# Vision transformer block with patch embedding, attention and low-rank-modified GELU MLP

A Trainium2 kernel in raw Bass, and a series of changes to it. Each change is traced through the code, then its result is given.

The kernel embeds image patches, applies a norm and masked attention with a residual, then a second norm and a GELU hidden layer with token-derived low-rank terms, in two halves of eight images split into groups of three, three and two. PE runs matmuls and transposes into eight PSUM banks that many stages reuse, while ACT and DVE copy the banks to SBUF, take exponentials, gelus and norm statistics, and split operands into high and low parts. GPSIMD computes the reciprocal square roots and some factor copies, and the sync queue moves data, including a round trip of attention outputs through a DRAM scratch tensor. Each engine has its own instruction stream, and only counting semaphores order the engines. The wait tables in functions such as `attend`, `project` and `hidden_high` guard each new use of a bank against the bank's earlier readers.

## The inputs

The reference program's inputs, by name, type and shape:

~~~text
x: float32 [16, 3, 96, 96]
cls_tok: float32 [1, 1, 256]
L0_tok_W: float32 [256, 768]
L0_tok_b: float32 [256]
L0_tok_cls_token: float32 [1, 1, 256]
L0_tok_pos_embedding: float32 [1, 37, 256]
L0_attn_wq: float32 [256, 256]
L0_attn_wk: float32 [256, 256]
L0_attn_wv: float32 [256, 256]
L0_attn_wo: float32 [256, 256]
L0_ffn_W1: float32 [1024, 256]
L0_ffn_b1: float32 [1024]
L0_ffn_W2: float32 [256, 1024]
L0_ffn_b2: float32 [256]
L0_ffn_scale: float32 []
~~~

## The kernel

This version passes the check below. Parts that the changes do not touch are left out, as marked.

~~~python
from contextlib import ExitStack
import numpy as np
import concourse.bass as bass
from concourse import mybir
F32 = mybir.dt.float32
F32R = mybir.dt.float32r
ALU = mybir.AluOpType
ACT = mybir.ActivationFunctionType
P = 128
B, CH, IMG, PATCH = 16, 3, 96, 16
NPATCH = (IMG // PATCH) ** 2
S = NPATCH + 2
D = 256
KD = CH * PATCH * PATCH
HID = 1024
EPS = 1e-5
KC, DC, HC = KD // P, D // P, HID // P
HALVES = 2
HB = B // HALVES
HT = HB * S
GROUP_IMAGES = (3, 3, 2)
GH = len(GROUP_IMAGES)
NG = HALVES * GH
GT = max(GROUP_IMAGES) * S
BLOCKS = (P, P, HT - 2 * P)
RANK = 4
PIECES = 3
PK = KC // PIECES
NROWS = 3 + 1 + NPATCH
LO_ROWS = 64
BANK = 512
WARM = 10
OFF_BLOCK = 1e30
C_ID = 0
C_ATT = C_ID + P
C_PM = C_ATT + 3
C_GM = C_PM + HB
C_IM = C_GM + HB
C_SE = C_IM + RANK
C_SP = C_SE + 1
C_IND = C_SP + 1
NCONST = C_IND + GT
def constants():
# ... lines 44 to 55 left out
    for t in range(GT):
        s = t % S
        for row in ([0] if s == 0 else [1, 3] if s == 1 else [2, 2 + s]):
            c[row, C_IND + t] = 1.0
            c[LO_ROWS + row, C_IND + t] = 1.0
    return c
def images_of(g):
    return sum(GROUP_IMAGES[:g % GH]), GROUP_IMAGES[g % GH]
def span(g):
    b0, nb = images_of(g)
    return slice(b0 * S, (b0 + nb) * S), nb * S
def build(nc, x_t, w_t, rows, consts, wq, wk, wv_t, wo_t, w1_t, w2_t, b1_t, b2_t, scale, out_t):
    ctx = ExitStack()
    with ctx:
        def sb(name, shape, dt=F32):
            return ctx.enter_context(nc.sbuf_tensor(name, shape, dt))
        def sem(name):
            return ctx.enter_context(nc.semaphore(name))
        scratch = nc.dram_tensor("scratch", [B, D, S], F32, kind="Internal").ap()
# ... lines 75 to 96 left out
        scale_sb = sb("scale_sb", [P, 1])
        warm = sb("warm", [1, 2])
        warm_in = sb("warm_in", [P, P])
        expo = sb("expo", [GT, 1])
        h = sb("h", [GT, NG, D])
        xn = sb("xn", [GT, NG, D])
        stats = sb("stats", [GT, 4, GH, 6])
        mv = sb("mv", [GT, 4, GH, 2])
# ... lines 105 to 108 left out
        tT = sb("tT", [P, HALVES, DC, HT])
        v = sb("v", [GT, NG, D])
        sc = sb("sc", [GT, NG, GT])
        pr = sb("pr", [GT, NG, GT])
        negmax = sb("negmax", [GT, NG])
        rsum = sb("rsum", [GT, NG])
        rinv = sb("rinv", [GT, NG])
        pT = sb("pT", [GT, NG, GT])
        oT = sb("oT", [P, HALVES, HB, DC, S])
        o2T = sb("o2T", [P, HALVES, DC, HT])
        h2 = sb("h2", [GT, NG, D])
        h2T = xT
        x2T = w[:, :, :].rearrange("p k d -> p (k d)")[:, 0:HALVES * DC * HT].rearrange(
# ... lines 122 to 136 left out
        outT = tT
        xr_flat = xr[:, :, :, :].rearrange("p h k t -> p (h k t)")
        xh_flat = x_hi[:, :, :, :].rearrange("p h k t -> p (h k t)")
        o2 = [flat[:, HC * HT:HC * HT + len(BLOCKS) * D].rearrange("p (o d) -> p o d", d=D)
              for flat in (xr_flat, xh_flat.bitcast(F32))]
        gr = xr_flat[:, 0:HC * HT].rearrange("p (k t) -> p k t", k=HC)
        g_hi = xh_flat[:, 0:HC * HT].rearrange("p (k t) -> p k t", k=HC)
        g_lo = x_lo[:, :, :, :].rearrange("p h k t -> p (h k t)")[:, 0:HC * HT].rearrange("p (k t) -> p k t", k=HC)
        bank = [ctx.enter_context(nc.psum_tensor(f"bank{i}", [P, BANK], F32)) for i in range(8)]
        def tok_bank(g):
            return bank[g % GH]
        def xT_bank(half, c):
            return bank[((3, 4), (1, 2))[half][c]]
        def t_bank(half, c):
            return bank[((5, 6), (3, 4))[half][c]]
        def v_bank(g):
            return bank[(7, 0, 6, 5, 0, 7)[g]]
        def score_bank(g):
            return bank[(3, 4, 5, 1, 2, 6)[g]]
        pT_bank = score_bank
        def oT_bank(g):
            return bank[(7, 0, 6, 5, 3, 4)[g]]
        def o2T_bank(half, c):
            return bank[((3, 4), (2, 6))[half][c]]
        def y_bank(g):
            return bank[(0, 7, 5, 2, 6, 0)[g]]
        def hid_bank(k):
            return bank[(1, 3, 4, 5)[k % 4]]
        def x2T_bank(half, c):
            return bank[((2, 6), (0, 7))[half][c]]
        end_bank = (bank[2], bank[6])
        even_bank, odd_bank = bank[0], bank[7]
        ld_w = [sem(f"ld_tok_w{i}") for i in range(PIECES)]
        ld_x = [sem(f"ld_x{i}") for i in range(HALVES * PIECES)]
        ld_w0 = [sem(f"ld_first_w{k}") for k in range(PK)]
        ld_x0 = [sem(f"ld_first_x{k}") for k in range(PK)]
        ld_rows, ld_con, ld_qk, ld_wv, ld_wo = sem("ld_rows"), sem("ld_con"), sem("ld_qk"), sem("ld_wv"), sem("ld_wo")
        ld_w1, ld_w2, ld_vec = sem("ld_hid_w"), sem("ld_out_w"), sem("ld_vec")
        st_o = [sem(f"st_o{i}") for i in range(HALVES)]
        ld_o = [sem(f"ld_o{i}") for i in range(HALVES)]
        st_out = sem("st_out")
        whi_done, wlo_done, xhi_done, xlo_done = sem("whi_done"), sem("wlo_done"), sem("xhi_done"), sem("xlo_done")
        rows_done, w1hi_done, w1lo_done, w2hi_done, w2lo_done = (
            sem("rows_done"), sem("w1hi_done"), sem("w1lo_done"), sem("w2hi_done"), sem("w2lo_done"))
        pe_tok, pe_amat, pe_xT, pe_T, pe_v, pe_s, pe_pT, pe_oT, pe_o2T, pe_y = (
            sem(n) for n in ("pe_tok", "pe_amat", "pe_xT", "pe_T", "pe_v", "pe_s", "pe_pT", "pe_oT", "pe_o2T", "pe_y"))
        pe_x2T, pe_h2T, pe_p, pe_ev, pe_e4, pe_f1, pe_g, pe_out, pe_f2 = (
            sem(n) for n in ("pe_x2T", "pe_h2T", "pe_p", "pe_ev", "pe_e4", "pe_f1", "pe_g", "pe_out", "pe_f2"))
        h_ready, var_ready, rstd_ready, xn_ready, amat_ready, xT_first, xT_second, tT_ready, v_ready = (
            sem(n) for n in ("h_ready", "var_ready", "rstd_ready", "xn_ready", "amat_ready", "xT_first", "xT_second",
                             "tT_ready", "v_ready"))
        sc_ready, exp_ready, pr_ready, pT_ready, oT_ready, o2T_ready, h2_ready = (
            sem(n) for n in ("sc_ready", "exp_ready", "pr_ready", "pT_ready", "oT_ready", "o2T_ready", "h2_ready"))
        x2T_first, x2T_second, x2hi_first, x2hi_second, x2lo_ready, h2T_ready, phi_ready, pm_ready, ev_ready, odd1_ready, even1_ready, even2_ready, odd2_ready, e4_ready, gelu_ready, gs_ready, gm_ready, out_ready = (
            sem(n) for n in ("x2T_first", "x2T_second", "x2hi_first", "x2hi_second", "x2lo_ready", "h2T_ready", "phi_ready", "pm_ready", "ev_ready",
                             "odd1_ready", "even1_ready", "even2_ready", "odd2_ready", "e4_ready",
                             "gelu_ready", "gs_ready", "gm_ready", "out_ready"))
        init_done, dve_chain, warm_ready = sem("init_done"), sem("dve_chain"), sem("warm_ready")
        def factors(half, first, c):
            return x2T[:, half, c, :].rearrange("p (b s) -> p s b", s=S)[:, first:first + 2 * RANK - 1:2, :]
        def inner(t):
            return t.unsqueeze(2).to_broadcast([P, RANK, 4, HB])
        def outer(t):
            return t.unsqueeze(1).to_broadcast([P, RANK, RANK, HB])
        def four(t):
            return t.rearrange("p (i r b) -> p i r b", i=RANK, b=HB)
        block = ctx.enter_context(nc.Block())
        @block.sync
        def _(sync):
# ... lines 206 to 223 left out
            sync.dma_start(w2[:, :, :], w2_t).then_inc(ld_w2, 16)
            sync.dma_start(b1_sb[:, :], b1_t).then_inc(ld_vec, 16)
            sync.dma_start(b2_sb[:, :], b2_t).then_inc(ld_vec, 16)
            sync.dma_start(scale_sb[:, :], scale.to_broadcast([P, 1])).then_inc(ld_vec, 16)
            for half in range(HALVES):
                for n, (b0, b1) in enumerate(((0, sum(GROUP_IMAGES[:2])), (sum(GROUP_IMAGES[:2]), HB))):
                    sync.wait_ge(oT_ready, GH * half + n + 2)
                    sync.dma_start(scratch[HB * half + b0:HB * half + b1, :, :]
                                   .rearrange("b (c p) q -> p (b c) q", c=DC),
# ... lines 233 to 245 left out
        def _(pool):
            nc.gpsimd.memset(expo[:, :], -0.5).then_inc(init_done, 1)
            nc.gpsimd.memset(warm_in[:, :], 0.0).then_inc(warm_ready, 1)
            pool.wait_ge(init_done, 1)
            def powers(n):
                for i in range(GH):
                    t = span(i)[1]
                    pool.wait_ge(var_ready, GH * n + i + 1)
                    nc.gpsimd.tensor_tensor(rstd[0:t, n, i:i + 1], ve[0:t, n, i:i + 1], expo[0:t, 0:1],
                                            ALU.pow).then_inc(rstd_ready, 1)
            for n in range(3):
                powers(n)
            def second_factors(half):
                pool.wait_ge(x2T_first, half + 1)
                pool.wait_ge(x2T_second, half + 1)
                for c in range(DC):
                    nc.gpsimd.tensor_copy(four(even2[:, half, c, :]), outer(factors(half, 9, c))).then_inc(even2_ready, 1)
                for c in range(DC):
                    nc.gpsimd.tensor_copy(odd2[:, half, c, :].rearrange("p (i b) -> p i b", i=RANK),
                                          factors(half, 10, c)).then_inc(odd2_ready, 1)
# ... lines 266 to 269 left out
        def _(act):
            act.wait_ge(init_done, 1)
            nc.scalar.activation(warm[0:1, 0:1], expo[0:1, 0:1], ACT.Exp)
            def x_high(i):
                act.wait_ge(ld_x[i], 16)
                half, k = i // PIECES, slice(PK * (i % PIECES), PK * (i % PIECES + 1))
                nc.scalar.copy(x_hi[:, half, k, :], xr[:, half, k, :]).then_inc(xhi_done, 1)
            def w_high(i):
                for landed in (ld_w0 if i == 0 else ld_w[i:i + 1]):
                    act.wait_ge(landed, 16)
                k = slice(PK * i, PK * (i + 1))
                nc.scalar.copy(w_hi[:, k, :], w[:, k, :]).then_inc(whi_done, 1)
            def h_rows(g):
                n = span(g)[1]
                act.wait_ge(pe_tok, g + 1)
                nc.scalar.copy(h[0:n, g, :], tok_bank(g)[0:n, 0:D]).then_inc(h_ready, 1)
            def move_xT(half):
                act.wait_ge(pe_xT, DC * half + 1)
                nc.scalar.copy(xT[:, half, 0, :], xT_bank(half, 0)[:, 0:HT]).then_inc(xT_first, 1)
            def move_v(g):
                n = span(g)[1]
                act.wait_ge(pe_v, g + 1)
                nc.scalar.copy(v[0:n, g, :], v_bank(g)[0:n, 0:D]).then_inc(v_ready, 1)
            def exps(g):
                n = span(g)[1]
                act.wait_ge(sc_ready, g + 1)
                nc.scalar.activation(pr[0:n, g, 0:n], sc[0:n, g, 0:n], ACT.Exp, bias=negmax[0:n, g:g + 1],
                                     scale=-1.0, accum_out=rsum[0:n, g:g + 1]).then_inc(exp_ready, 1)
            def move_oT(g):
                b0, nb = images_of(g)
                act.wait_ge(pe_oT, g + 1)
                nc.scalar.copy(oT[:, g // GH, b0:b0 + nb, :, :], oT_bank(g)[:, 0:DC * nb * S]
                               .rearrange("p (c b q) -> p b c q", c=DC, b=nb))\
                    .then_inc(oT_ready, 1)
            def move_o2T(half, c):
                act.wait_ge(pe_o2T, DC * half + c + 1)
                nc.scalar.copy(o2T[:, half, c, :], o2T_bank(half, c)[:, 0:HT]).then_inc(o2T_ready, 1)
            def move_x2T(half):
                act.wait_ge(pe_x2T, DC * half + 1)
                nc.scalar.copy(x2_hi[:, half, 0, :], x2T_bank(half, 0)[:, 0:HT]).then_inc(x2hi_first, 1)
                nc.scalar.copy(x2T[:, half, 0, :], x2T_bank(half, 0)[:, 0:HT]).then_inc(x2T_first, 1)
            def first_factors(half):
                act.wait_ge(x2T_first, half + 1)
                act.wait_ge(x2T_second, half + 1)
                if half:
                    act.wait_ge(pe_p, half)
                    act.wait_ge(pe_ev, half)
                for c in range(DC):
                    nc.scalar.copy(four(even1[:, c, :]), inner(factors(half, 1, c))).then_inc(even1_ready, 1)
                for c in range(DC):
                    nc.scalar.copy(four(odd1[:, c, :]), inner(factors(half, 2, c))).then_inc(odd1_ready, 1)
            def move_h2T(half):
                for c in range(DC):
                    act.wait_ge(pe_h2T, DC * half + c + 1)
                    nc.scalar.copy(h2T[:, half, c, :], end_bank[c][:, 0:HT]).then_inc(h2T_ready, 1)
            def p_high(half):
                act.wait_ge(pe_p, half + 1)
                if half:
                    act.wait_ge(pm_ready, half)
                nc.scalar.copy(p_hi[:, :], odd_bank[:, 0:HT]).then_inc(phi_ready, 1)
            def gelus(half, ks):
                for k in ks:
                    act.wait_ge(pe_f1, HC * half + k + 1)
                    if half:
                        act.wait_ge(pe_g, 1)
                    nc.scalar.activation(gr[:, k, :], hid_bank(k)[:, 0:HT], ACT.Gelu,
                                         bias=b1_sb[:, k:k + 1]).then_inc(gelu_ready, 1)
            def w1_high(c):
                act.wait_ge(ld_w1, 16)
                nc.scalar.copy(w1_hi[:, c, :], w1[:, c, :]).then_inc(w1hi_done, 1)
            def w2_high(c):
                act.wait_ge(ld_w2, 16)
                k = slice(4 * c, 4 * c + 4)
                nc.scalar.copy(w2_hi[:, k, :], w2[:, k, :]).then_inc(w2hi_done, 1)
            for i in range(1, PIECES):
                w_high(i)
                x_high(i)
            w_high(0)
            for g in range(GH):
                x_high(PIECES + g)
                h_rows(g)
            act.wait_ge(pe_amat, 1)
            nc.scalar.mul(amat[:, :, :].rearrange("p c d -> p (c d)"), bank[5][:, :], -0.25).then_inc(amat_ready, 1)
            move_xT(0)
            h_rows(3)
            w1_high(0)
            w1_high(1)
            w2_high(0)
            move_v(0)
            for g in range(GH):
                exps(g)
            w2_high(1)
            h_rows(4)
            h_rows(5)
            move_v(1)
            move_oT(0)
            move_v(2)
            move_oT(1)
            move_xT(1)
            move_oT(2)
            move_v(3)
            for g in range(GH, NG):
                exps(g)
            move_v(4)
            move_v(5)
            move_o2T(0, 0)
            nc.scalar.activation(warm[0:1, 1:2], expo[0:1, 0:1], ACT.Gelu)
            for g in range(GH, NG):
                move_oT(g)
            move_x2T(0)
            first_factors(0)
            p_high(0)
            move_o2T(1, 0)
            act.wait_ge(ld_vec, 48)
            gelus(0, range(6))
            move_h2T(0)
            gelus(0, range(6, 7))
            move_h2T(1)
            gelus(0, range(7, HC))
            move_x2T(1)
            first_factors(1)
            p_high(1)
            gelus(1, range(HC))
        @block.vector
        def _(dve):
            chained = [0]
            def then(instruction):
                chained[0] += 1
                instruction.then_inc(dve_chain, 1)
                dve.wait_ge(dve_chain, chained[0])
            def w_low(i):
                k = slice(PK * i, PK * (i + 1))
                for landed in (ld_w0 if i == 0 else ld_w[i:i + 1]):
                    dve.wait_ge(landed, 16)
                dve.wait_ge(whi_done, i if i else PIECES)
                nc.vector.tensor_tensor(w_lo[:, k, :], w[:, k, :], w_hi[:, k, :], ALU.subtract).then_inc(wlo_done, 1)
            def x_low(i):
                half, k = i // PIECES, slice(PK * (i % PIECES), PK * (i % PIECES + 1))
                dve.wait_ge(ld_x[i], 16)
                dve.wait_ge(xhi_done, i)
                nc.vector.tensor_tensor(x_lo[:, half, k, :], xr[:, half, k, :], x_hi[:, half, k, :],
                                        ALU.subtract).then_inc(xlo_done, 1)
            def norm_begin(n, rows_, ready, g):
                t, i = span(g)[1], g % GH
                dve.wait_ge(ready, g + 1)
                nc.vector.bn_stats(stats[0:t, n, i, :], rows_[0:t, g, :]).then_inc(dve_chain, 1)
                chained[0] += 1
                return chained[0]
            def norm_end(n, g, stats_written):
                t, i = span(g)[1], g % GH
                dve.wait_ge(dve_chain, stats_written)
                then(nc.vector.bn_aggr(mv[0:t, n, i, :], stats[0:t, n, i, :]))
                nc.vector.tensor_scalar(ve[0:t, n, i:i + 1], mv[0:t, n, i, 1:2], EPS, None, ALU.add)\
                    .then_inc(var_ready, 1)
            def norm_stats(n, rows_, ready, g):
                norm_end(n, g, norm_begin(n, rows_, ready, g))
            def norm_rows(n, rows_, g):
                t, i = span(g)[1], g % GH
                dve.wait_ge(rstd_ready, GH * n + i + 1)
                if n >= HALVES:
                    dve.wait_ge(pe_xT, DC * (n - 1))
                nc.vector.tensor_scalar(xn[0:t, g, :], rows_[0:t, g, :], mv[0:t, n, i, 0:1], rstd[0:t, n, i:i + 1],
                                        ALU.subtract, ALU.mult).then_inc(xn_ready, 1)
            def move_xT(half):
                dve.wait_ge(pe_xT, DC * half + DC)
                nc.vector.tensor_copy(xT[:, half, 1, :], xT_bank(half, 1)[:, 0:HT]).then_inc(xT_second, 1)
            def move_o2T(half, c):
                dve.wait_ge(pe_o2T, DC * half + c + 1)
                nc.vector.tensor_copy(o2T[:, half, c, :], o2T_bank(half, c)[:, 0:HT]).then_inc(o2T_ready, 1)
            def move_T(half):
                for c in range(DC):
                    dve.wait_ge(pe_T, DC * half + c + 1)
                    nc.vector.tensor_copy(tT[:, half, c, :], t_bank(half, c)[:, 0:HT]).then_inc(tT_ready, 1)
            def masked_max(g):
                nb = images_of(g)[1]
                n = nb * S
                dve.wait_ge(pe_s, g + 1)
                nc.vector.tensor_tensor_reduce(
                    out=sc[0:n, g, 0:n].rearrange("p (b k) -> p b k", k=S),
                    in0=score_bank(g)[0:n, 0:n].rearrange("p (b k) -> p b k", k=S),
                    in1=con[0:n, C_ATT:C_ATT + nb].unsqueeze(2).to_broadcast([n, nb, S]),
                    scale=1.0, scalar=3e38, op0=ALU.add, op1=ALU.min,
                    accum_out=negmax[0:n, g:g + 1]).then_inc(sc_ready, 1)
            def softmax_end(g):
                n = span(g)[1]
                dve.wait_ge(exp_ready, g + 1)
                then(nc.vector.reciprocal(rinv[0:n, g:g + 1], rsum[0:n, g:g + 1]))
                nc.vector.tensor_scalar(pr[0:n, g, 0:n], pr[0:n, g, 0:n], rinv[0:n, g:g + 1], None,
                                        ALU.mult).then_inc(pr_ready, 1)
            def move_pT(g):
                n = span(g)[1]
                dve.wait_ge(pe_pT, g + 1)
                nc.vector.tensor_copy(pT[0:n, g, 0:n], pT_bank(g)[0:n, 0:n]).then_inc(pT_ready, 1)
            def residual(g):
                n = span(g)[1]
                dve.wait_ge(pe_y, g + 1)
                nc.vector.tensor_tensor(h2[0:n, g, :], y_bank(g)[0:n, 0:D], h[0:n, g, :], ALU.add)\
                    .then_inc(h2_ready, 1)
            def second_norm(half):
                begun = None
                for g in range(GH * half, GH * (half + 1)):
                    residual(g)
                    if begun is not None:
                        norm_end(2 + half, g - 1, begun)
                    begun = norm_begin(2 + half, h2, h2_ready, g)
                    if g > GH * half:
                        norm_rows(2 + half, h2, g - 1)
                norm_end(2 + half, g, begun)
                norm_rows(2 + half, h2, g)
            def second_T(half):
                dve.wait_ge(pe_x2T, DC * half + DC)
                nc.vector.tensor_copy(x2_hi[:, half, 1, :], x2T_bank(half, 1)[:, 0:HT]).then_inc(x2hi_second, 1)
                nc.vector.tensor_copy(x2T[:, half, 1, :], x2T_bank(half, 1)[:, 0:HT]).then_inc(x2T_second, 1)
            def x2_low(half):
                for c in range(DC):
                    dve.wait_ge((x2T_first, x2T_second)[c], half + 1)
                    nc.vector.tensor_tensor(x2_lo[:, half, c, :], x2T[:, half, c, :], x2_hi[:, half, c, :],
                                            ALU.subtract).then_inc(x2lo_ready, 1)
            def factors_ready(half):
                dve.wait_ge(pe_ev, half + 1)
                then(nc.vector.tensor_scalar(ev_raw[:, :], even_bank[:, 0:D], scale_sb[:, 0:1], None, ALU.mult))
                then(nc.vector.tensor_copy(ev_hi[:, :], ev_raw[:, :]))
                nc.vector.scalar_tensor_tensor(out=ev[:, half, :], in0=ev_raw[:, :],
                                               scalar=con[:, C_SE:C_SE + 1], in1=ev_hi[:, :],
                                               op0=ALU.mult, op1=ALU.subtract).then_inc(ev_ready, 1)
            def second_even(half):
                dve.wait_ge(pe_e4, half + 1)
                for j in range(RANK):
                    rows_ = slice(32 * j, 32 * (j + 1))
                    last = nc.vector.tensor_tensor(
                        e4[rows_, half, :].rearrange("p (i o) -> p i o", i=RANK),
                        even_bank[rows_, j:D:RANK].unsqueeze(1).to_broadcast([32, RANK, D // RANK]),
                        con[rows_, C_IM:C_IM + RANK].unsqueeze(2).to_broadcast([32, RANK, D // RANK]), ALU.mult)
                last.then_inc(e4_ready, 1)
            def projection_parts(half):
                dve.wait_ge(phi_ready, half + 1)
                then(nc.vector.scalar_tensor_tensor(out=p_part[:, :], in0=odd_bank[:, 0:HT],
                                                    scalar=con[:, C_SP:C_SP + 1], in1=p_hi[:, :],
                                                    op0=ALU.mult, op1=ALU.subtract))
                nc.vector.tensor_tensor(
                    pm[:, half, :].rearrange("p (b s) -> p b s", s=S),
                    p_part[:, :].rearrange("p (b s) -> p b s", s=S),
                    con[:, C_PM:C_PM + HB].unsqueeze(2).to_broadcast([P, HB, S]), ALU.mult).then_inc(pm_ready, 1)
            def split_g(half, ks):
                for k in ks:
                    dve.wait_ge(gelu_ready, HC * half + k + 1)
                    if half:
                        dve.wait_ge(pe_out, 1)
                    then(nc.vector.tensor_copy(g_hi[:, k, :], gr[:, k, :]))
                    nc.vector.tensor_tensor(g_lo[:, k, :], gr[:, k, :], g_hi[:, k, :], ALU.subtract)\
                        .then_inc(gs_ready, 1)
            def mask_g(half):
                dve.wait_ge(pe_g, half + 1)
                nc.vector.scalar_tensor_tensor(
                    out=gm[:, half, :].rearrange("p (b s) -> p b s", s=S),
                    in0=odd_bank[:, 0:HT].rearrange("p (b s) -> p b s", s=S), scalar=scale_sb[:, 0:1],
                    in1=con[:, C_GM:C_GM + HB].unsqueeze(2).to_broadcast([P, HB, S]),
                    op0=ALU.mult, op1=ALU.mult).then_inc(gm_ready, 1)
            def finish(half):
                for c in range(DC):
                    dve.wait_ge(pe_f2, DC * half + c + 1)
                    dve.wait_ge(h2T_ready, DC * half + c + 1)
                    nc.vector.scalar_tensor_tensor(out=outT[:, half, c, :], in0=end_bank[c][:, 0:HT],
                                                   scalar=b2_sb[:, c:c + 1], in1=h2T[:, half, c, :],
                                                   op0=ALU.add, op1=ALU.add).then_inc(out_ready, 1)
            def w1_low(c):
                dve.wait_ge(w1hi_done, c + 1)
                nc.vector.tensor_tensor(w1_lo[:, c, :], w1[:, c, :], w1_hi[:, c, :], ALU.subtract).then_inc(w1lo_done, 1)
            def w2_low(c):
                k = slice(4 * c, 4 * c + 4)
                dve.wait_ge(w2hi_done, c + 1)
                nc.vector.tensor_tensor(w2_lo[:, k, :], w2[:, k, :], w2_hi[:, k, :], ALU.subtract).then_inc(w2lo_done, 1)
# ... lines 542 to 556 left out
            norm_stats(0, h, h_ready, 1)
            norm_rows(0, h, 0)
            norm_stats(0, h, h_ready, 2)
            norm_rows(0, h, 1)
            norm_rows(0, h, 2)
            x_low(PIECES + 2)
            move_xT(0)
            norm_stats(1, h, h_ready, 3)
            move_T(0)
            norm_rows(1, h, 3)
            for g in range(GH):
                masked_max(g)
# ... lines 569 to 572 left out
            norm_stats(1, h, h_ready, 4)
            norm_rows(1, h, 4)
            for g in range(GH):
                move_pT(g)
# ... lines 577 to 591 left out
            x2_low(0)
            dve.wait_ge(ld_vec, 48)
            factors_ready(0)
            projection_parts(0)
            move_o2T(1, 1)
            second_norm(1)
            split_g(0, range(6))
# ... lines 599 to 613 left out
        def _(pe):
            ident = con[:, C_ID:C_ID + P]
            def three(out, s_hi, s_lo, m_hi, m_lo, start, stop):
                nc.tensor.matmul(out, s_lo, m_hi, start=start, stop=False)
                nc.tensor.matmul(out, s_hi, m_lo, start=False, stop=False)
                return nc.tensor.matmul(out, s_hi, m_hi, start=False, stop=stop)
            def tok_piece(g, i):
                half, (cols, n) = g // GH, span(g)
                for k in range(PK * i, PK * (i + 1)):
                    three(tok_bank(g)[0:n, 0:D], x_hi[:, half, k, cols], x_lo[:, half, k, cols],
                          w_hi[:, k, :], w_lo[:, k, :], k == 0, False)
            def tok_rows(g):
                n = span(g)[1]
                pe.wait_ge(rows_done, 1)
                nc.tensor.matmul(tok_bank(g)[0:n, 0:D], ind[:, 0:n], add_hl[:, :], start=False, stop=True)\
                    .then_inc(pe_tok, 1)
            def tok_group(g, pieces=range(PIECES)):
                pe.wait_ge(h_ready, g - GH + 1)
                pe.wait_ge(wlo_done, PIECES)
                for i in pieces:
                    pe.wait_ge(xlo_done, PIECES + i)
                    tok_piece(g, i)
                if PIECES - 1 in pieces:
                    tok_rows(g)
            def to_T(rows_, half, c, out, done, ready=None, before=0):
                for g in range(half * GH, (half + 1) * GH):
                    cols, n = span(g)
                    if ready is not None:
                        pe.wait_ge(ready, before + g + 1)
                    last = nc.tensor.transpose(out[:, cols], rows_[0:n, g, P * c:P * (c + 1)], ident[0:n, 0:n])
                last.then_inc(done, 1)
            def x_T(half):
                if half:
                    pe.wait_ge(h_ready, NG)
                for c in range(DC):
                    to_T(xn, half, c, xT_bank(half, c), pe_xT, xn_ready)
            def t_T(half):
                pe.wait_ge(amat_ready, 1)
                if half:
                    pe.wait_ge(pT_ready, 2)
                for k in range(DC):
                    pe.wait_ge((xT_first, xT_second)[k], half + 1)
                    for c in range(DC):
                        last = nc.tensor.matmul(t_bank(half, c)[:, 0:HT], amat[:, k, P * c:P * (c + 1)],
                                                xT[:, half, k, :], start=k == 0, stop=k == DC - 1)
                        if k == DC - 1:
                            last.then_inc(pe_T, 1)
            def values(g):
                half, (cols, n) = g // GH, span(g)
                pe.wait_ge(ld_wv, 16)
                if g:
                    pe.wait_ge(*((h_ready, 4), (tT_ready, DC), (pT_ready, GH), (oT_ready, 2), (oT_ready, 1))[g - 1])
                for k in range(DC):
                    last = nc.tensor.matmul(v_bank(g)[0:n, 0:D], xT[:, half, k, cols], wv_sb[:, k, :],
                                            start=k == 0, stop=k == DC - 1)
                last.then_inc(pe_v, 1)
            def scores(g):
                half, (cols, n) = g // GH, span(g)
                pe.wait_ge(tT_ready, DC * (half + 1))
                if half:
                    pe.wait_ge(oT_ready, GH)
                for k in range(DC):
                    last = nc.tensor.matmul(score_bank(g)[0:n, 0:n], tT[:, half, k, cols], xT[:, half, k, cols],
                                            start=k == 0, stop=k == DC - 1)
                last.then_inc(pe_s, 1)
            def attend_T(g):
                n = span(g)[1]
                pe.wait_ge(pr_ready, g + 1)
                nc.tensor.transpose(pT_bank(g)[0:n, 0:n], pr[0:n, g, 0:n], ident[0:n, 0:n]).then_inc(pe_pT, 1)
            def attend(g):
                n = span(g)[1]
                pe.wait_ge(pT_ready, g + 1)
                pe.wait_ge(v_ready, g + 1)
                pe.wait_ge(*((v_ready, 1), (v_ready, 2), (v_ready, 3), (v_ready, 4), (o2T_ready, DC), (o2T_ready, DC))[g])
                for c in range(DC):
                    last = nc.tensor.matmul(oT_bank(g)[:, c * n:(c + 1) * n], v[0:n, g, P * c:P * (c + 1)],
                                            pT[0:n, g, 0:n], start=True, stop=True)
                last.then_inc(pe_oT, 1)
            def o2_T(half):
                pe.wait_ge(*((tT_ready, DC * HALVES), (x2T_first, 1))[half])
                if half:
                    pe.wait_ge(x2T_second, 1)
                pe.wait_ge(ld_o[half], 32)
                for c in range(DC):
                    for i, n in enumerate(BLOCKS):
                        last = nc.tensor.transpose(o2T_bank(half, c)[:, P * i:P * i + n],
                                                   o2[half][0:n, i, P * c:P * (c + 1)], ident[0:n, 0:n])
                    last.then_inc(pe_o2T, 1)
            def project(g):
                half, (cols, n) = g // GH, span(g)
                pe.wait_ge(ld_wo, 16)
                pe.wait_ge(o2T_ready, DC * (half + 1))
                pe.wait_ge(*((v_ready, 5), (v_ready, 6), (oT_ready, 4), (o2T_ready, DC * HALVES),
                             (o2T_ready, DC * HALVES), (ev_ready, 1))[g])
                for k in range(DC):
                    last = nc.tensor.matmul(y_bank(g)[0:n, 0:D], o2T[:, half, k, cols], wo_sb[:, k, :],
                                            start=k == 0, stop=k == DC - 1)
                last.then_inc(pe_y, 1)
            def x2_T(half):
                if half:
                    pe.wait_ge(ev_ready, 1)
                    pe.wait_ge(pm_ready, 1)
                else:
                    pe.wait_ge(pT_ready, NG)
                for c in range(DC):
                    to_T(xn, half, c, x2T_bank(half, c), pe_x2T, xn_ready, NG)
            def h2_T(half):
                if half:
                    pe.wait_ge(h2_ready, NG)
                    pe.wait_ge(h2T_ready, DC)
                else:
                    pe.wait_ge(h2_ready, 5)
                for c in range(DC):
                    to_T(h2, half, c, end_bank[c], pe_h2T)
            def first_even_rows(half):
                pe.wait_ge(even1_ready, DC * (half + 1))
                pe.wait_ge(*((h2_ready, 1), (x2T_first, 2))[half])
                for c in range(DC):
                    last = nc.tensor.transpose(even_bank[:, P * c:P * (c + 1)], even1[:, c, :], ident)
                last.then_inc(pe_ev, 1)
            def projection(half):
                pe.wait_ge(x2T_second, half + 1)
                pe.wait_ge(odd1_ready, DC * (half + 1))
                pe.wait_ge(*((h2_ready, GH), (pm_ready, 1))[half])
                for c in range(DC):
                    last = nc.tensor.matmul(odd_bank[:, 0:HT], odd1[:, c, :], x2T[:, half, c, :],
                                            start=c == 0, stop=c == DC - 1)
                last.then_inc(pe_p, 1)
            def second_even_rows(half):
                pe.wait_ge(even2_ready, DC * (half + 1))
                pe.wait_ge(ev_ready, HALVES)
                for c in range(DC):
                    last = nc.tensor.transpose(even_bank[:, P * c:P * (c + 1)], even2[:, half, c, :], ident)
                last.then_inc(pe_e4, 1)
            def hidden_high(half, k):
                pe.wait_ge(w1lo_done, DC)
                pe.wait_ge(x2hi_first, half + 1)
                if k >= 4:
                    pe.wait_ge(gelu_ready, HC * half + k - 3)
                elif half:
                    pe.wait_ge(gelu_ready, HC - 3 + k)
                else:
                    pe.wait_ge(*((pT_ready, 4), (oT_ready, 5), (oT_ready, NG), (h2_ready, GH))[k])
                cols = slice(P * k, P * (k + 1))
                for c in range(DC):
                    if c:
                        pe.wait_ge(x2hi_second, half + 1)
                    for part in (w1_lo, w1_hi):
                        nc.tensor.matmul(hid_bank(k)[:, 0:HT], part[:, c, cols], x2_hi[:, half, c, :],
                                         start=c == 0 and part is w1_lo, stop=False)
            def hidden_low(half, k):
                for c in range(DC):
                    pe.wait_ge(x2lo_ready, DC * half + c + 1)
                    nc.tensor.matmul(hid_bank(k)[:, 0:HT], w1_hi[:, c, P * k:P * (k + 1)], x2_lo[:, half, c, :],
                                     start=False, stop=False)
            def hidden_low_rank(half, k):
                i, c = k // 2, k % 2
                pe.wait_ge(pm_ready, half + 1)
                pe.wait_ge(ev_ready, half + 1)
                nc.tensor.matmul(hid_bank(k)[:, 0:HT], ev[32 * i:32 * (i + 1), half, P * c:P * (c + 1)],
                                 pm[32 * i:32 * (i + 1), half, :], start=False, stop=True).then_inc(pe_f1, 1)
            def output(half, k, cs):
                pe.wait_ge(*((h2T_ready, DC * HALVES), (out_ready, DC))[half])
                pe.wait_ge(w2lo_done, k // 4 + 1)
                pe.wait_ge(gs_ready, HC * half + k + 1)
                for c in cs:
                    cols = slice(P * c, P * (c + 1))
                    last = three(end_bank[c][:, 0:HT], w2_hi[:, k, cols], w2_lo[:, k, cols], g_hi[:, k, :],
                                 g_lo[:, k, :], k == 0, False)
                return last
            def hidden_on_odd(half):
                pe.wait_ge(gelu_ready, HC * (half + 1))
                pe.wait_ge(odd2_ready, DC * (half + 1))
                pe.wait_ge(pm_ready, HALVES)
                for c in range(DC):
                    for j in range(RANK):
                        last = nc.tensor.matmul(odd_bank[32 * j:32 * (j + 1), 0:HT], odd2[:, half, c, :],
                                                gr[:, DC * j + c, :], start=c == 0, stop=c == DC - 1)
                last.then_inc(pe_g, 1)
            def output_low_rank(half, cs):
                pe.wait_ge(gm_ready, half + 1)
                pe.wait_ge(e4_ready, half + 1)
                for c in cs:
                    nc.tensor.matmul(end_bank[c][:, 0:HT], e4[:, half, P * c:P * (c + 1)], gm[:, half, :],
                                     start=False, stop=True).then_inc(pe_f2, 1)
            def hidden(half, k):
                hidden_high(half, k)
                hidden_low(half, k)
                hidden_low_rank(half, k)
            pe.wait_ge(warm_ready, 1)
            for _ in range(WARM):
                nc.tensor.matmul(bank[7][:, 0:P], warm_in[:, :], warm_in[:, :], start=True, stop=True)
            for k in range(PK):
                pe.wait_ge(ld_w0[k], 16)
# ... lines 808 to 820 left out
            for c in range(DC):
                for k in range(DC):
                    last = nc.tensor.matmul(bank[5][:, D * c:D * (c + 1)], wq_sb[:, k, P * c:P * (c + 1)],
                                            wk_sb[:, k, :], start=k == 0, stop=k == DC - 1)
            last.then_inc(pe_amat, 1)
# ... lines 826 to 844 left out
            values(3)
            for g in range(GH, NG):
                scores(g)
            values(4)
            values(5)
            for g in range(GH, NG):
                attend_T(g)
            o2_T(0)
# ... lines 853 to 899 left out
def kernel(x, cls_tok, L0_tok_W, L0_tok_b, L0_tok_cls_token, L0_tok_pos_embedding, L0_attn_wq, L0_attn_wk,
# ... lines 901 to 903 left out
    def chunks(a):
        a = np.asarray(a)
        return np.ascontiguousarray(a.reshape(-1, P, a.shape[1]).transpose(1, 0, 2))
# ... lines 907 to 923 left out
    args = [nc.dram_tensor(k, a.shape, mybir.dt.from_np(a.dtype), kind="ExternalInput").ap() for k, a in arrays.items()]
    out_t = nc.dram_tensor("out_t", (DC, P, B * S), F32, kind="ExternalOutput").ap()
# ... lines 926 to 929 left out
~~~

## The check

Each version is built for the chip and then run in the instruction-level simulator with its race detector on. The run must end, and the outputs must be finite and agree with the reference within bounds. A version can fail by a data race (a PSUM bank conflict among them), a semaphore race, a deadlock, NaN or inf, wrong values, a read of memory that it has not written, or a refusal by the build. The simulator fills memory that was never written with NaN and refuses most reads of bytes that still belong to an earlier tile.

## Change 1, to the kernel above

~~~diff
--- before.py
+++ after.py
@@ -753,7 +753,7 @@
                 elif half:
                     pe.wait_ge(gelu_ready, HC - 3 + k)
                 else:
-                    pe.wait_ge(*((pT_ready, 4), (oT_ready, 5), (oT_ready, NG), (h2_ready, GH))[k])
+                    pe.wait_ge(*((pT_ready, 4), (oT_ready, 4), (oT_ready, 5), (oT_ready, NG))[k])
                 cols = slice(P * k, P * (k + 1))
                 for c in range(DC):
                     if c:
~~~

This replaces the `hidden_high` waits for `k` of 1, 2 and 3 in the first half with `oT_ready` at 4, 5 and `NG`, leaving every bank assignment alone. Two things are to be checked: whether `move_oT(4)` and `move_oT(5)` have finished reading `bank[3]` and `bank[4]` before `hidden_high` writes them, and whether `residual(2)` has finished reading `bank[5]` before `hidden_high(0, 3)` writes it.

`oT_bank(4)` and `oT_bank(5)` are `bank[3]` and `bank[4]`, which `hidden_high` writes for `k` of 1 and 2. `move_oT(4)` raises `oT_ready` to 5 and `move_oT(5)` to 6, so the new counts of 4 and 5 do not cover them. Every `hidden_high(0, k)` also waits for `x2hi_first` at 1, raised by `move_x2T(0)`, which ACT issues after `for g in range(GH, NG):` with `move_oT(g)`. The Trainium skill's PSUM page makes ScalarE's queue strict FIFO and attached increments fire on completion. Both reads are therefore over, and the new waits ask for nothing beyond `x2hi_first`.

`y_bank(2)` is `bank[5]`; `residual(2)` reads it and raises `h2_ready` to 3. `x2hi_first` needs `pe_x2T` from `x2_T(0)`, which waits for `xn_ready` at `NG + 3` = 9. That ninth count is `norm_rows(2, h2, 2)`, whose statistics begin after `h2_ready` at 3. `residual(2)` has thus finished before `hidden_high(0, 3)`, and `project(2)` already waited for `move_oT(3)` through `(oT_ready, 4)`.

Verdict: it passes the check.

Result: the version passed the check.

## Change 2, to the kernel above

~~~diff
--- before.py
+++ after.py
@@ -727,7 +727,7 @@
                     to_T(h2, half, c, end_bank[c], pe_h2T)
             def first_even_rows(half):
                 pe.wait_ge(even1_ready, DC * (half + 1))
-                pe.wait_ge(*((h2_ready, 1), (x2T_first, 2))[half])
+                pe.wait_ge(*((h2_ready, 2), (x2T_first, 2))[half])
                 for c in range(DC):
                     last = nc.tensor.transpose(even_bank[:, P * c:P * (c + 1)], even1[:, c, :], ident)
                 last.then_inc(pe_ev, 1)
~~~

This makes `first_even_rows(0)` wait for `h2_ready` at 2 instead of 1 before it transposes into `even_bank`. Two things are to be checked: whether `residual(1)` can raise `h2_ready` to 2 without any work that PE issues after `first_even_rows(0)`, and whether every earlier reader of `bank[0]`, `residual(0)` included, has finished before those transposes write it.

`first_even_rows(0)` first waits for `even1_ready` at 2, which ACT's `first_factors(0)` raises after `x2T_first` and `x2T_second` at 1. Both of those follow `x2_T(0)`, which waits for `xn_ready` at `NG + 3` = 9. The ninth count is DVE's `norm_rows(2, h2, 2)`, whose statistics begin after `dve.wait_ge(ready, g + 1)` with `ready` as `h2_ready` and `g` as 2. So `h2_ready` is already 3 when PE reaches the new wait, and `residual(1)` needs nothing that PE issues later.

ACT reads `bank[0]` in `h_rows(0)`, `h_rows(3)`, `move_v(1)`, `move_v(4)` and `move_oT(1)`. All stand ahead of `first_factors(0)` on ACT, whose queue is strict FIFO by the Trainium skill's PSUM page, so `even1_ready` covers them. DVE reads it in `residual(0)`, which makes the first `h2_ready` increment; only DVE raises that semaphore, so 2 includes it. `project(5)` and `x2_T(1)` also write `bank[0]`, but both wait for `ev_ready` at 1, which follows `pe_ev` from these transposes.

Verdict: it passes the check.

Result: the version passed the check.

## Change 3, to the kernel above

~~~diff
--- before.py
+++ after.py
@@ -155,7 +155,7 @@
             return bank[(3, 4, 5, 1, 2, 6)[g]]
         pT_bank = score_bank
         def oT_bank(g):
-            return bank[(7, 0, 6, 5, 3, 4)[g]]
+            return bank[(7, 0, 6, 3, 4, 5)[g]]
         def o2T_bank(half, c):
             return bank[((3, 4), (2, 6))[half][c]]
         def y_bank(g):
~~~

This moves the second-half `oT_bank` entries from banks 5, 3, 4 to banks 3, 4, 5 and leaves every wait as it was. Two things are to be checked: whether `move_o2T(0, 0)` has finished reading `bank[3]` before `attend(3)` writes it, and whether `attend(5)` with `move_oT(5)` and `project(2)` with `residual(2)` are ordered so that neither overwrites the other's unread result in `bank[5]`.

`o2_T(0)` transposes into `bank[3]`, and `move_o2T(0, 0)` on ACT copies columns 0 to 303 of it after `pe_o2T` at 1. `attend(3)` needs the product of `attend_T(3)`, and PE issues `attend_T` for all three groups and then `o2_T(0)`, so `attend(3)` comes after `o2_T(0)`. It now writes columns 0 to 227 of `bank[3]`. Its waits are `pT_ready` at 4 and `v_ready` at 4, twice. `v_ready` at 4 is `move_v(3)`, and ACT must still pass `move_v(4)` and `move_v(5)` before `move_o2T(0, 0)`. No wait in `attend(3)` names `o2T_ready`, so PE can write the bank before or during the ACT copy.

`oT_bank(5)` and `y_bank(2)` are now both `bank[5]`. `project(2)` waits for `oT_ready` at 4, which is `move_oT(3)`, and `attend(5)` waits for `o2T_ready` at 2, which says nothing of `residual(2)`. Neither function's waits order the pair, a second fault. Both need `o2T_ready` at 2, so the unordered copy of `bank[3]` is met first.

Verdict: it fails with a data race.

Result: the version failed with a data race.

~~~text
PsumBankConflict: PSUM bank conflict (core 0): Activation READ(bank3) and the earlier PE WRITE(bank3) both use PSUM bank 3, partitions 0-31, and nothing orders them: the earlier instruction is PE instruction #180 and engine Activation is only synchronized with PE instructions through #175. Two engines may not access one 2048-byte PSUM bank within the same 32-partition quadrant at the same time, reads included and whether or not their bytes overlap (here partitions 0-127 on PE and 0-127 on Activation): the bank is one single-ported RAM per partition and the hardware does not arbitrate. On trn2 the NEFF runs to completion and NRT reports TRAINIUM_NC_ERROR_TYPE_PSUM_COLLISION (NRT_EXEC_COMPLETED_WITH_ERR, code 1004), a colliding read can return corrupted data and a colliding Activation or DVE write is mostly dropped; measured for every pairing of a PE write, an Activation read or write and a DVE read or write in one block, clean across quadrants and across banks. Order the two with a semaphore wait, or put them on different banks. (neuron-cc's scheduler fences such pairs, in a pass concourse does not run; Tile serializes the accesses to each PSUM bank.)
[cut]
~~~
